# A change to a kernel

A Trainium2 kernel in raw Bass. Each change is traced through the code before it is run; then its result is given, and at the end why.

## The inputs

From the reference program:

~~~python
kernel_name = 'mk_audio_tower_d2_tok_audfeat2048_r4_8ef179'
~~~

The reference program's inputs, by name, type and shape:

~~~text
x: float32 [128, 96, 512]
L0_attn_wq: float32 [512, 512]
L0_attn_wk: float32 [128, 512]
L0_attn_wv: float32 [128, 512]
L0_attn_wo: float32 [512, 512]
L0_ffn_w1: float32 [1365, 512]
L0_ffn_w3: float32 [1365, 512]
L0_ffn_w2: float32 [512, 1365]
L1_attn_Wq: float32 [512, 512]
L1_attn_Wk: float32 [512, 128]
L1_attn_Wv: float32 [512, 128]
L1_attn_Wo: float32 [512, 512]
L1_ffn_gate_up_packed: int32 [2816, 64]
L1_ffn_gate_up_scales: float16 [4, 2816]
L1_ffn_down_packed: int32 [512, 176]
L1_ffn_down_scales: float16 [11, 512]
~~~

## The kernel

This version passes the check below. Parts that the changes do not touch are left out, as marked.

~~~python
import numpy as np
import concourse.bass as bass
from concourse import mybir
from contextlib import ExitStack
F32 = mybir.dt.float32
F16 = mybir.dt.float16
BF16 = mybir.dt.bfloat16
I32 = mybir.dt.int32
ALU = mybir.AluOpType
ACT = mybir.ActivationFunctionType
AX = mybir.AxisListType
def loop_pairs(eng, step, first, loop_from, loop_to, last):
# ... lines 13 to 19 left out
def wait(eng, sem, count):
    if not isinstance(count, int) or count > 0:
        eng.wait_ge(sem, count)
# ... lines 23 to 27 left out
def semaphores(nc, ctx, prefix):
    made = []
    def make(name):
        made.append(nc.alloc_semaphore(prefix + name))
        return made[-1]
    def end():
        nc.clear_and_free_semaphores(made)
        nc.all_engine_barrier()
    ctx.callback(end)
    return make
def inside(t, tiles):
    return not isinstance(t, int) or 0 <= t < tiles
def token_mixer(nc, x, ident_dram, h_dram, SEQS=128):
    C, T = x.shape[1] // 3, x.shape[2]
    P = 128
    B = P // C
    NT = T // P
    TILES = SEQS // B
    SCALE = float(C) ** -0.5
# ... lines 47 to 52 left out
    with ExitStack() as ctx:
        sb = lambda name, shape, dt: ctx.enter_context(nc.sbuf_tensor(name, shape, dt))
        sem = semaphores(nc, ctx, "")
# ... lines 56 to 104 left out
        FIRST, FROM, TO, LAST = -4, 4, (TILES - 3) // 2 * 2, TILES + 2
        VALUES_AT, TOKENS_AT, MAXIMA_AT = 6, 14, 10
        block = ctx.enter_context(nc.Block())
        @block.sync
        def _(sp):
            sp.dma_start(ident[:, :], ident_dram).then_inc(ident_in, 16)
            def load(t, u):
                if inside(t, TILES):
                    wait_alone(sp, sp_passed, xlo_done, t - 1)
                    for part in range(2):
                        sp.dma_start(xqk[u][:, part, :], x[bass.ds(t * B, B)][:, part * C:(part + 1) * C, :])\
                            .then_inc(qk_in[u], 16)
            def load_values(t, u):
                if inside(t, TILES):
                    wait_alone(sp, sp_passed, vt_ready, t - 1)
                    sp.dma_start(xv[u][:, :], x[bass.ds(t * B, B)][:, 2 * C:3 * C, :]).then_inc(v_in[u], 16)
            def store(t, u):
                if inside(t, TILES):
                    wait_alone(sp, sp_passed, htok_ready, t + 1)
                    sp.dma_start(h_dram[bass.ds(t * P, P), :], htok[u][:, :]).then_inc(stored[u], 16)
            def stack(t, u, b):
                if inside(t, TILES):
                    wait_alone(sp, sp_passed, xlo_done, t + 1)
                    wait_alone(sp, sp_passed, s2_ready, 8 * (t - 2) + 2 * b + 2)
                    c = slice(b * C, (b + 1) * C)
                    for g, (lo, hi) in enumerate(((0, 2), (0, 3), (1, 2))):
                        sp.dma_start(qk[u][g * C:(g + 1) * C, :, b, :],
                                     xs[u][c, lo:hi + 1:hi - lo, :]).then_inc(stacked[u][b], 16)
            def maxima(t, u):
                if inside(t, TILES):
                    wait_alone(sp, sp_passed, mrow_done, t + 1)
                    for part in range(2):
                        sp.dma_start(qk[u][KS + part:KS + part + 1, 0, :, :]
                                     .rearrange("o b (i t) -> o (b i) t", i=NT),
                                     mrow[:, part, :]).then_inc(mrow_in, 16)
            def step(k, u):
                n = 2 * k + u
                load(n + 4, u)
                load_values(n + 1, 1 - u)
                store(n - 2, u)
                stack(n + 2, u, 0)
                stack(n + 2, u, 1)
                maxima(n + 1, 1 - u)
                stack(n + 2, u, 2)
                stack(n + 2, u, 3)
            loop_pairs(sp, step, FIRST, FROM, TO, LAST)
            for u in range(2):
                sp.wait_ge(stored[u], 16 * (TILES // 2))
        @block.gpsimd
        def _(pool):
            def x_lo(t, u):
                if inside(t, TILES):
                    wait(pool, xhi_done, t + 1)
                    pool.tensor_tensor(xs[u][:, 1:4:2, :], xqk[u][:, :, :], xs[u][:, 0:4:2, :],
                                       ALU.subtract).then_inc(xlo_done, 1)
            def probs_lo(t, b):
                if inside(t, TILES):
                    wait(pool, phi_done, 8 * t + 2 * b + 1)
                    pool.tensor_tensor(plo[b][:, 1, :], prob[b][:, 1, :], phi[b][:, 1, :],
                                       ALU.subtract).then_inc(plo_pool, 1)
            def step(k, u):
                n = 2 * k + u
                for b in range(B):
                    if b == 1:
                        x_lo(n + 3, 1 - u)
                    probs_lo(n, b)
            loop_pairs(pool, step, FIRST, FROM, TO, LAST)
        @block.scalar
        def _(act):
            def x_hi(t, u, half):
                if inside(t, TILES):
                    wait(act, qk_in[u], 32 * (half + 1))
                    for b in range(B):
                        wait(act, stacked[u][b], 48 * half)
                    nc.scalar.copy(xs[u][:, 0:4:2, :], xqk[u][:, :, :]).then_inc(xhi_done, 1)
            def values_in(t, u):
                if inside(t, TILES):
                    wait(act, vt_ready, t + 1)
                    wait(act, pv_done, 4 * (t - 1))
                    if isinstance(t, int) and t < 2:
                        wait(act, ones_set, 6)
                    nc.scalar.copy(vhi[u][:, 1:NT, :, 0:C], vT[:, 1:NT, :].rearrange("p j (b c) -> p j b c", b=B))\
                        .then_inc(v_ready, 1)
                    nc.scalar.copy(v[u][:, :, 0:C], vT[:, 0, :].rearrange("p (b c) -> p b c", b=B))\
                        .then_inc(v_ready, 1)
            def exps(t, b, h):
                if inside(t, TILES):
                    wait(act, s2_ready, 8 * t + 2 * b + h + 1)
                    if h == 0:
                        wait(act, pv_done, 4 * (t - 1) + b + 1)
                    nc.scalar.activation(prob[b][:, 2 * h:2 * h + 2, :], s2[:, h, :, :], ACT.Exp,
                                         scale=SCALE).then_inc(exp_done, 1)
            def probs_hi(t, b, h):
                if inside(t, TILES):
                    tiles = slice(2, 4) if h else slice(1, 2)
                    wait(act, exp_done, 8 * t + 2 * b + h + 1)
                    nc.scalar.copy(phi[b][:, tiles, :], prob[b][:, tiles, :]).then_inc(phi_done, 1)
            def tokens_out(t, u, half):
                if inside(t, TILES):
                    wait(act, htr_done, t + 1)
                    wait(act, stored[u], 16 * half)
                    nc.scalar.copy(htok[u][:, :], bankB[:, :]).then_inc(htok_ready, 1)
            def step(k, u):
                n = 2 * k + u
                for b in range(B):
                    for h in range(2):
                        exps(n, b, h)
                        probs_hi(n, b, h)
                        if b == 1 and h == 0:
                            values_in(n, u)
                    if b == 0:
                        x_hi(n + 3, 1 - u, k + 1 + u)
                tokens_out(n - 1, 1 - u, k + (u - 1) // 2)
            loop_pairs(act, step, FIRST, FROM, TO, LAST)
        @block.vector
        def _(dve):
# ... lines 221 to 231 left out
            def probs_lo(t, b):
                if inside(t, TILES):
                    wait(dve, phi_done, 8 * t + 2 * b + 2)
                    nc.vector.tensor_tensor(plo[b][:, 2:4, :], prob[b][:, 2:4, :], phi[b][:, 2:4, :],
                                            ALU.subtract).then_inc(plo_done, 1)
            def values_lo(t, u):
                if inside(t, TILES):
                    wait(dve, v_ready, 2 * t + 2)
                    nc.vector.tensor_tensor(vlo[u][:, 1:NT, :, :], vT[:, 1:NT, :].rearrange("p j (b c) -> p j b c", b=B),
                                            vhi[u][:, 1:NT, :, 0:C], ALU.subtract).then_inc(vlo_done, 1)
            def maxima_parts(t):
                if inside(t, TILES):
# ... lines 244 to 247 left out
                    nc.vector.tensor_tensor(mrow[:, 1, :], bankA[0:SLOTS, 0:P], mrow[:, 0, :],
                                            ALU.subtract).then_inc(mrow_done, 1)
# ... lines 250 to 288 left out
        def _(pe):
# ... lines 290 to 317 left out
            def sum_values(t, u, q):
                if inside(t, TILES):
                    b, i = divmod(q, NT)
                    if i == 0:
                        wait(pe, plo_pool, 4 * t + b + 1)
                        wait(pe, plo_done, 4 * t + b + 1)
                        if b == 0:
                            wait(pe, vlo_done, t + 1)
                            wait(pe, mrow_done, min(t + 2, TILES) if isinstance(t, int) else t + 2)
# ... lines 327 to 329 left out
                    rows = slice(i * P, (i + 1) * P)
# ... lines 331 to 350 left out
            def step(k, u):
                n = 2 * k + u
                for g in range(SLOTS):
# ... lines 354 to 360 left out
                    if g == TOKENS_AT:
                        tokens(n - 1, 1 - u)
                    if g == MAXIMA_AT:
                        maxima(n + 1, 1 - u)
# ... lines 365 to 371 stand in the diff
    KT = DM // P
    G = HKV // 2
    DQ, DKV = R * HKV * D, HKV * D
    DALL = DQ + 2 * DKV
    NB = HKV * B * L
    SB = max(1, NB // 512)
    W = D + 1
    SCALE, EPS = float(D) ** -0.5, 1e-5
    with ExitStack() as ctx:
        sb = lambda name, shape, dt: ctx.enter_context(nc.sbuf_tensor(pre + name, shape, dt))
        sem = semaphores(nc, ctx, pre)
        ps = lambda name, shape, dt: ctx.enter_context(nc.psum_tensor(pre + name, shape, dt))
        pair = lambda name, shape, dt: [sb(f"{name}{i}", shape, dt) for i in range(2)]
        ident = sb("ident", [P, P], F32)
        ident16 = sb("ident16", [P, P], F16)
        select = sb("select", [96, P], BF16)
        bias = sb("bias", [96, NB], BF16)
# ... lines 389 to 394 stand in the diff
            cos = sb("cos", [P, 16], F32)
            sin = sb("sin", [P, 2, 8], F32)
            turned = sb("turned", [P, DQ + DKV], F32)
            crossed = sb("crossed", [P, DQ + DKV], F32)
            rot = sb("rot", [P, DQ + DKV], F32)
        hin, hres, hout = pair("hin", [P, DM], F32), pair("hres", [P, DM], F32), pair("hout", [P, DM], F32)
        stats, mv, rstd = pair("stats", [P, 6], F32), pair("mv", [P, 2], F32), pair("rstd", [P, 1], F32)
        veps = pair("veps", [P, 1], F32)
        xn = pair("xn", [P, DM], F32)
        xhi, xlo = pair("xhi", [P, KT, P], F16), pair("xlo", [P, KT, P], F16)
        qkv = pair("qkv", [P, DALL], F32)
        qs = sb("qs", [P, R, HKV, 2, D], F16)
        kp = sb("kp", [P, 2, HKV, 2, D], F16)
        v16, vrest = sb("v16", [P, DKV], F16), sb("vrest", [P, DKV], F32)
        vhi, vlo = pair("vhi", [P, HKV, B, W], F16), pair("vlo", [P, HKV, B, W], F16)
        qT = sb("qT", [P, 2, B, R, L], F16)
        kT = sb("kT", [P, 2, 2, B, G, L], F16)
        mx = sb("mx", [P, HKV * B], F32)
        shifted = sb("shifted", [P, NB], F32)
        prob = sb("prob", [P, HKV, B, L], F32)
        pThi, pTlo = sb("pThi", [P, HKV, P], F16), sb("pTlo", [P, HKV, P], F16)
        rden = sb("rden", [P, 2, G, B], F32)
        y = sb("y", [P, B, HKV, D], F32)
        yThi, yTlo = sb("yThi", [P, R, B, L], F16), sb("yTlo", [P, R, B, L], F16)
        bankA = ps("bankA", [P, 512], F32)
        bankB = ps("bankB", [P, 512], F32)
        bankC = ps("bankC", [P, 512], F32)
        bankD = ps("bankD", [P, 1024], F16)
        bankS = ps("bankS", [P, 1024], F32)
        bankO = ps("bankO", [P, 2, 512], F32)
# ... lines 425 to 431 stand in the diff
        stored = [sem(f"stored{i}") for i in range(2)]
        names = ("stats_done mv_done veps_done rstd_done xn_done xT_ready xhi_done xlo_done q_ready kv_ready "
                 "q_copied kv_copied turned_done crossed_done rot_done qhi_done qlo_done khi_done klo_done "
                 "v16_done vrest_done v_done qT_ready kT_ready qT_copied kT_act kT_dve s_ready max_done "
                 "shift_done exp_done pT_ready pThi_done pTlo_done o_ready rden_done y_done yT_ready "
                 "yThi_done yTlo_done z_ready out_done sp_passed pool_passed dve_passed").split()
        s = {n: sem(n) for n in names}
        FIRST, FROM, TO, LAST = -5, 4, (TILES - 5) // 2 * 2, TILES + 2
        block = ctx.enter_context(nc.Block())
        @block.sync
        def _(sp):
            consts = [(ident, "ident"), (ident16, "ident16"), (select, "select"), (bias, pre + "bias"),
                      (own, "own")]
            if rope:
                consts += [(cos, "cos"), (sin, "sin")]
            for dst, name in consts:
# ... lines 448 to 456 stand in the diff
                    sp.dma_start(hin[u][:, :], h_dram[bass.ds(t * P, P), :]).then_inc(h_in[u], 16)
            def load_residual(t, u):
                if inside(t, TILES):
                    wait_alone(sp, s["sp_passed"], s["out_done"], t - 1)
                    sp.dma_start(hres[u][:, :], h_dram[bass.ds(t * P, P), :]).then_inc(res_in[u], 16)
            def store(t, u):
                if inside(t, TILES):
                    wait_alone(sp, s["sp_passed"], s["out_done"], t + 1)
                    sp.dma_start(out_dram[bass.ds(t * P, P), :], hout[u][:, :]).then_inc(stored[u], 16)
            def step(k, u):
                n = 2 * k + u
                load(n + 5, 1 - u)
                store(n - 2, u)
                load_residual(n, u)
            loop_pairs(sp, step, FIRST, FROM, TO, LAST)
            for u in range(2):
                sp.wait_ge(stored[u], 16 * (TILES // 2))
        @block.gpsimd
        def _(pool):
            pool.wait_ge(c_in, 16 * (7 if rope else 5))
            pool.wait_ge(set_up, 8)
            def inverse_deviation(t, u):
                if inside(t, TILES):
                    wait(pool, s["veps_done"], t + 1)
                    pool.tensor_tensor(rstd[u][:, :], veps[u][:, :], minus_half[:, :], ALU.pow)\
                        .then_inc(s["rstd_done"], 1)
            def cross(t, u, part):
                if inside(t, TILES) and rope:
                    wait_alone(pool, s["pool_passed"], s[("q_copied", "kv_copied")[part]], t + 1)
                    if part == 0:
                        wait_alone(pool, s["pool_passed"], s["rot_done"], t)
                    cols = (slice(0, DQ), slice(DQ, DQ + DKV))[part]
                    n = (DQ, DKV)[part] // 16
                    src = qkv[u][:, cols].rearrange("p (h i e) -> p h i e", e=2, i=8)
                    dst = crossed[:, cols].rearrange("p (h i e) -> p h i e", e=2, i=8)
                    for e in range(2):
                        pool.tensor_tensor(dst[:, :, :, e], src[:, :, :, 1 - e],
                                           sin[:, e, :].unsqueeze(1).broadcast_to([P, n, 8]),
                                           ALU.mult).then_inc(s["crossed_done"], 1)
            def values(t, u):
                if inside(t, TILES):
                    wait_alone(pool, s["pool_passed"], s["kv_copied"], t + 1)
                    wait_alone(pool, s["pool_passed"], s["o_ready"], t - 1)
                    v = qkv[u][:, DQ + DKV:DALL]
                    spread = lambda a: a.rearrange("p (h d) -> p h d", h=HKV).unsqueeze(2)\
                        .broadcast_to([P, HKV, B, D])
                    mask = own[:, :].unsqueeze(1).unsqueeze(3).broadcast_to([P, HKV, B, D])
                    pool.tensor_copy(v16[:, :], v).then_inc(s["v16_done"], 1)
                    pool.tensor_tensor(vhi[u][:, :, :, 0:D], spread(v), mask, ALU.mult).then_inc(s["v_done"], 1)
                    wait_alone(pool, s["pool_passed"], s["v16_done"], t + 1)
                    pool.tensor_tensor(vrest[:, :], v, v16[:, :], ALU.subtract).then_inc(s["vrest_done"], 1)
                    wait_alone(pool, s["pool_passed"], s["vrest_done"], t + 1)
                    pool.tensor_tensor(vlo[u][:, :, :, 0:D], spread(vrest[:, :]), mask, ALU.mult)\
                        .then_inc(s["v_done"], 1)
            def step(k, u):
                n = 2 * k + u
                values(n + 1, 1 - u)
                inverse_deviation(n + 4, u)
                cross(n + 2, u, 0)
                cross(n + 2, u, 1)
            loop_pairs(pool, step, FIRST, FROM, TO, LAST)
        @block.scalar
# ... lines 519 to 526 stand in the diff
                    wait(act, s["qT_ready"], t + 1)
                    wait(act, s["s_ready"], t)
                    for f in range(2):
                        last = nc.scalar.copy(qT[:, f, :, :, :].rearrange("p b r q -> p r b q"),
                                              bankD[:, f * R * P:(f + 1) * R * P]
                                              .rearrange("p (r b q) -> p r b q", r=R, b=B))
                    last.then_inc(s["qT_copied"], 1)
            def copy_kT(t):
                if inside(t, TILES):
                    wait(act, s["kT_dve"], t + 1)
                    for j in range(G // 2, G):
                        rows = slice(j * P // G, (j + 1) * P // G)
                        last = nc.scalar.copy(kT[rows, :, :, :, j, :].rearrange("p a f b k -> p (a f b) k"),
                                              kTp[rows, :].rearrange("p (n k) -> p n k", k=L))
# ... lines 541 to 557 left out
            def copy_q(t, u):
                if inside(t, TILES):
# ... lines 560 to 562 left out
                    nc.scalar.copy(qkv[u][:, 0:DQ], bankB[:, 0:DQ]).then_inc(s["q_copied"], 1)
            def copy_kv(t, u):
                if inside(t, TILES):
                    wait(act, s["kv_ready"], t + 1)
                    nc.scalar.copy(qkv[u][:, DQ:DALL], bankC[:, 0:2 * DKV]).then_inc(s["kv_copied"], 1)
# ... lines 568 to 580 left out
            def qk_hi(t, u):
                if inside(t, TILES):
# ... lines 583 to 588 left out
                    src = rot if rope else qkv[u]
                    nc.scalar.copy(qs[:, :, :, 0, :], src[:, 0:DQ].rearrange("p (h r d) -> p r h d", h=HKV, r=R))\
                        .then_inc(s["qhi_done"], 1)
                    nc.scalar.copy(kp[:, 0, :, :, :], src[:, DQ:DQ + DKV].rearrange("p (h d) -> p h d", h=HKV)
                                   .unsqueeze(2).broadcast_to([P, HKV, 2, D])).then_inc(s["khi_done"], 1)
# ... lines 594 to 608 left out
        @block.vector
        def _(dve):
# ... lines 611 to 613 left out
            dve.wait_ge(c_in, 16 * (7 if rope else 5))
            for u in range(2):
                nc.vector.tensor_copy(vhi[u][:, :, :, D], own[:, :].unsqueeze(1).broadcast_to([P, HKV, B]))\
                    .then_inc(set_up, 1)
            dve.memset(vlo[0][:, :, :, D], 0.0)
            dve.memset(vlo[1][:, :, :, D], 0.0).then_inc(set_up, 1)
            dve.wait_ge(w_hi, 1)
# ... lines 621 to 627 stand in the diff
                    nc.vector.bn_stats(stats[u][:, :], hin[u][:, :]).then_inc(s["stats_done"], 1)
            def mean_variance(t, u):
                if inside(t, TILES):
                    wait_alone(dve, s["dve_passed"], s["stats_done"], t + 1)
                    nc.vector.bn_aggr(mv[u][:, :], stats[u][:, :]).then_inc(s["mv_done"], 1)
            def variance_eps(t, u):
                if inside(t, TILES):
                    wait(dve, s["mv_done"], t + 1)
                    nc.vector.tensor_scalar(veps[u][:, :], mv[u][:, 1:2], EPS, None, ALU.add)\
                        .then_inc(s["veps_done"], 1)
            def x_normalised(t, u):
                if inside(t, TILES):
                    wait(dve, s["rstd_done"], t + 1)
                    wait(dve, s["xT_ready"], t - 1)
                    nc.vector.tensor_scalar(xn[u][:, :], hin[u][:, :], mv[u][:, 0:1], rstd[u][:, :],
                                            ALU.subtract, ALU.mult).then_inc(s["xn_done"], 1)
            def copy_kT(t):
                if inside(t, TILES):
                    wait(dve, s["kT_ready"], t + 1)
                    wait(dve, s["s_ready"], t)
                    for j in range(G // 2):
                        rows = slice(j * P // G, (j + 1) * P // G)
# ... lines 650 to 672 left out
            def x_lo(t, u):
                if inside(t, TILES):
                    wait(dve, s["xhi_done"], t + 1)
                    nc.vector.tensor_tensor(xlo[u][:, :, :], bankA[:, :].rearrange("p (j n) -> p j n", j=KT),
                                            xhi[u][:, :, :], ALU.subtract).then_inc(s["xlo_done"], 1)
            def probs_lo(t):
                if inside(t, TILES):
                    wait(dve, s["pThi_done"], t + 1)
                    nc.vector.tensor_tensor(pTlo[:, :, :], bankS[:, 0:HKV * P].rearrange("p (h n) -> p h n", h=HKV),
                                            pThi[:, :, :], ALU.subtract).then_inc(s["pTlo_done"], 1)
# ... lines 683 to 720 left out
            def qk_lo(t, u):
                if inside(t, TILES):
                    wait(dve, s["qhi_done"], t + 1)
                    src = rot if rope else qkv[u]
                    nc.vector.tensor_tensor(qs[:, :, :, 1, :], src[:, 0:DQ].rearrange("p (h r d) -> p r h d", h=HKV, r=R),
                                            qs[:, :, :, 0, :], ALU.subtract).then_inc(s["qlo_done"], 1)
                    wait(dve, s["khi_done"], t + 1)
                    nc.vector.tensor_tensor(kp[:, 1, :, :, :], src[:, DQ:DQ + DKV].rearrange("p (h d) -> p h d", h=HKV)
                                            .unsqueeze(2).broadcast_to([P, HKV, 2, D]),
                                            kp[:, 0, :, :, :], ALU.subtract).then_inc(s["klo_done"], 1)
# ... lines 731 to 749 left out
                qk_lo(n + 2, u)
                x_lo(n + 3, 1 - u)
            loop_pairs(dve, step, FIRST, FROM, TO, LAST)
        @block.tensor
# ... lines 754 to 760 stand in the diff
                    wait(pe, s["qT_copied"], t)
                    for f in range(2):
                        for r in range(R):
                            at = (f * R + r) * P
# ... lines 765 to 772 left out
                            at = (a * 2 + f) * P
                            last = nc.tensor.transpose(kTp[:, at:at + P],
                                                       kp[:, a, f * G:(f + 1) * G, :, :]
                                                       .rearrange("p g e d -> p (g e d)"), ident16[:, :])
# ... lines 777 to 782 stand in the diff
                    for r in range(R):
                        hi, lo = (a[:, r, :, :].rearrange("p b q -> p (b q)") for a in (yThi, yTlo))
                        for a, w in ((hi, wo[0]), (hi, wo[1]), (lo, wo[0])):
                            last = nc.tensor.matmul(bankB[:, :], a, w[:, r, :], start=n == 0, stop=n == 3 * R - 1)
                            n += 1
                    last.then_inc(s["z_ready"], 1)
            def scores(t):
                if inside(t, TILES):
# ... lines 791 to 794 left out
                    for i in range(SB):
                        span = slice(i * NB // SB, (i + 1) * NB // SB)
                        nc.tensor.matmul(S[:, span], select[:, :], bias[:, span], start=True, stop=False)
# ... lines 798 to 813 left out
            def project(t, u, out, cols, done, free, used):
                if inside(t, TILES):
# ... lines 816 to 823 left out
                    last.then_inc(s[done], 1)
# ... lines 825 to 842 left out
            def transpose_y(t):
                if inside(t, TILES):
                    wait(pe, s["y_done"], t + 1)
                    wait(pe, s["xlo_done"], t + 4 if not isinstance(t, int) else min(t + 4, TILES))
# ... lines 847 to 850 left out
            def step(k, u):
# ... lines 852 to 855 left out
                project(n + 2, u, bankB[:, 0:DQ], slice(0, DQ), "q_ready", "out_done", n - 1)
                transpose_y(n - 1)
                project(n + 2, u, bankC[:, 0:2 * DKV], slice(DQ, DALL), "kv_ready", "kT_act", n + 2)
                transpose_probs(n)
# ... lines 860 to 908 stand in the diff
                                 (1.0, scales[:, i:i + 1])):
# ... lines 910 to 924 stand in the diff
        self.nc, self.packed, self.scales, self.targets = nc, packed, scales, targets
        self.chunks = [(which, j, c, min(CH, words.shape[1] - c)) for which, words in enumerate(packed)
                       for j in range(words.shape[0] // self.WORDS) for c in range(0, words.shape[1], CH)]
        self.slots = len(self.chunks) + 3
        sb = lambda name, shape, dt: ctx.enter_context(nc.sbuf_tensor("fw_" + name, shape, dt))
        sem = semaphores(nc, ctx, "fw_")
        self.const = const
# ... lines 932 to 935 left out
        self.scale = [sb(f"scale{i}", [P, CH], F16) for i in range(3)]
# ... lines 937 to 940 left out
        self.arrived = [sem(f"arrived{i}") for i in range(3)]
        self.masked, self.prepared, self.joined, self.scaled, self.summed, self.valued, self.high, self.low = (
            sem(n) for n in "masked prepared joined scaled summed valued high low".split())
    def views(self, n):
        which, j, c, cols = self.chunks[n]
        return ([t[:, j, c:c + cols] for t in self.targets[which]],
                lambda bufs: bufs[n % len(bufs)][:, 0:cols])
    def load_tables(self, sp):
        for table, name in ((self.masks, "fp4_masks"), (self.factors, "fp4_factors"), (self.biases, "fp4_biases")):
            sp.dma_start(table[:, :], self.const[name]).then_inc(self.tables_in, 16)
    def load(self, eng, n):
        if 0 <= n < len(self.chunks):
            which, j, c, cols = self.chunks[n]
            _, v = self.views(n)
            if n >= 3:
                eng.wait_ge(self.valued, n - 2)
            eng.dma_start(v(self.words), self.packed[which][j * self.WORDS:(j + 1) * self.WORDS, c:c + cols]
                          .unsqueeze(1).broadcast_to([self.WORDS, 8, cols])).then_inc(self.arrived[n % 3], 16)
            eng.dma_start(v(self.scale), self.scales[which][j:j + 1, c:c + cols].broadcast_to([128, cols]))\
                .then_inc(self.arrived[n % 3], 16)
    def vector_code(self, dve, n):
        if 0 <= n < len(self.chunks):
            _, v = self.views(n)
# ... lines 964 to 966 left out
            dve.wait_ge(self.arrived[n % 3], 32 * (n // 3 + 1))
            if n >= 2:
                dve.wait_ge(self.summed, n - 1)
            self.nc.vector.tensor_tensor(v(self.code), v(self.words), self.masks[:, 0:1].broadcast_to([128, cols]),
                                         ALU.bitwise_and).then_inc(self.masked, 1)
    def vector_sign(self, dve, n):
        if 0 <= n < len(self.chunks):
            _, v = self.views(n)
# ... lines 975 to 978 left out
    def vector_join(self, dve, n):
        if 0 <= n < len(self.chunks):
            _, v = self.views(n)
# ... lines 982 to 984 left out
    def vector_low(self, dve, n):
        if 0 <= n < len(self.chunks):
            (hi, lo), v = self.views(n)
            dve.wait_ge(self.high, n + 1)
            self.nc.vector.tensor_tensor(lo, v(self.value), hi, ALU.subtract).then_inc(self.low, 1)
    def scalar_prepare(self, act, n):
        if 0 <= n < len(self.chunks):
            _, v = self.views(n)
            code, signs = v(self.code), v(self.words)
# ... lines 994 to 1001 left out
            activation(v(self.value), code, ACT.Copy, scale=self.factors[:, 0:1]).then_inc(self.prepared, 1)
# ... lines 1003 to 1009 left out
    def scalar_high(self, act, n):
        if 0 <= n < len(self.chunks):
            (hi, _), v = self.views(n)
            act.wait_ge(self.valued, n + 1)
            self.nc.scalar.copy(hi, v(self.value)).then_inc(self.high, 1)
    def pool_value(self, pool, n):
        if 0 <= n < len(self.chunks):
            _, v = self.views(n)
            signs = v(self.words).bitcast(F32)
            pool.wait_ge(self.prepared, 4 * n + 4)
            pool.wait_ge(self.arrived[n % 3], 32 * (n // 3 + 1))
            pool.tensor_tensor(signs, signs, v(self.scale), ALU.mult).then_inc(self.scaled, 1)
            pool.wait_ge(self.joined, n + 1)
            pool.tensor_tensor(v(self.value), v(self.value), v(self.code).bitcast(F32), ALU.add)\
                .then_inc(self.summed, 1)
            pool.wait_ge(self.scaled, n + 1)
            pool.wait_ge(self.summed, n + 1)
            pool.tensor_tensor(v(self.value), v(self.value), signs, ALU.mult).then_inc(self.valued, 1)
def feed_forward(nc, pre, h_dram, out_dram, gate, up, down, scales, const, HID, rms_out, GROUPS=8,
                 beside=None):
    P, DM, GT = 128, 512, 512
    KT, NT = DM // P, GT // P
    MT = (HID + P - 1) // P
    rows = [min(P, HID - m * P) for m in range(MT)]
    EPS, RMS_EPS = 1e-5, 1e-6
    TILES = GROUPS * NT
    assert MT % 2
    def slot(n, m):
        full = [g for g in range(GROUPS) if not FROM <= g < TO]
        if beside is None or not isinstance(n, int) or n not in full:
            return None
        return full.index(n) * MT + m
    with ExitStack() as ctx:
        sb = lambda name, shape, dt: ctx.enter_context(nc.sbuf_tensor(pre + name, shape, dt))
        sem = semaphores(nc, ctx, pre)
# ... lines 1045 to 1057 left out
        c_in, set_up = sem("c_in"), sem("set_up")
# ... lines 1059 to 1063 left out
        FIRST, FROM, TO, LAST = -1, 2, (GROUPS - 1) // 2 * 2, GROUPS + 1
        parts_x = [(x, w) for x in (0, 1) for w in range(len(gate)) if x + w < 2]
        xparts, gparts = (xhi, xlo), (ghi, glo)
        block = ctx.enter_context(nc.Block())
# ... lines 1068 to 1070 left out
        def _(sp):
            sp.dma_start(ident[:, :], const["ident"]).then_inc(c_in, 16)
            if beside is not None:
                beside.load_tables(sp)
            def load(g, i):
                if inside(g, GROUPS):
                    t = NT * g + i
                    wait_alone(sp, s["sp_passed"], s["xn_done"], t - 1)
                    sp.dma_start(hin[i % 2][:, :], h_dram[bass.ds(t * P, P), :]).then_inc(h_in[i % 2], 16)
            def residual(g, i):
                if inside(g, GROUPS):
                    t = NT * g + i
                    wait_alone(sp, s["sp_passed"], s["out_done"], t - 1)
                    sp.dma_start(hres[i % 2][:, :], h_dram[bass.ds(t * P, P), :]).then_inc(res_in[i % 2], 16)
            def store(g, i):
                if inside(g, GROUPS):
                    t = NT * g + i
                    wait_alone(sp, s["sp_passed"], s["out_done"], t + 1)
                    sp.dma_start(out_dram[bass.ds(t * P, P), :], hout[i % 2][:, :]).then_inc(stored[i % 2], 16)
# ... lines 1090 to 1118 left out
        def _(pool):
            pool.wait_ge(set_up, 1)
            def inverse_deviation(g, i):
                if inside(g, GROUPS):
                    wait(pool, s["veps_done"], NT * g + i + 1)
                    pool.tensor_tensor(rstd[i % 2][:, :], veps[i % 2][:, :], minus_half[:, :], ALU.pow)\
                        .then_inc(s["rstd_done"], 1)
            def inverse_rms(g, i):
                if inside(g, GROUPS) and rms_out:
                    wait(pool, s["ms_done"], NT * g + i + 1)
                    pool.tensor_tensor(rinv[i % 2][:, :], ms[i % 2][:, :], minus_half[:, :], ALU.pow)\
                        .then_inc(s["rinv_done"], 1)
            def step(k, u):
                n = 2 * k + u
                for m in range(MT):
                    if m in down_at:
                        inverse_rms(n - 1, down_at.index(m))
                    q = slot(n, m)
                    if q is not None:
                        beside.pool_value(pool, q - 1)
                    if m + 3 in norm_at:
                        inverse_deviation(n + 1, norm_at.index(m + 3))
            loop_pairs(pool, step, FIRST, FROM, TO, LAST)
        @block.scalar
        def _(act):
            def gate_act(g, m, u):
                if inside(g, GROUPS):
# ... lines 1146 to 1148 left out
                    nc.scalar.activation(act_out[(m + u) % 2][0:rows[m], :], gu[(m + u) % 2][0][0:rows[m], :], ACT.Silu,
                                         scale=scales[0:rows[m], 0:1] if scales is not None else 1.0)\
# ... lines 1151 to 1190 left out
        def _(dve):
# ... lines 1192 to 1221 left out
            def x_normalised(g, i):
                if inside(g, GROUPS):
# ... lines 1224 to 1226 left out
                    nc.vector.tensor_scalar(xn[:, :], hin[u][:, :], mv[u][:, 0:1], rstd[u][:, :],
                                            ALU.subtract, ALU.mult).then_inc(s["xn_done"], 1)
            def x_lo(g, i, u):
                if inside(g, GROUPS):
                    wait(dve, s["xhi_done"], NT * g + i + 1)
                    nc.vector.tensor_tensor(xlo[u][:, :, i * P:(i + 1) * P], px[:, :].rearrange("p (j n) -> p j n", j=KT),
                                            xhi[u][:, :, i * P:(i + 1) * P], ALU.subtract).then_inc(s["xlo_done"], 1)
# ... lines 1234 to 1238 left out
            def output(g, i, half):
                if inside(g, GROUPS):
# ... lines 1241 to 1244 left out
                    nc.vector.scalar_tensor_tensor(hout[u][:, :], pz[u][:, :],
                                                   rinv[u][:, :] if rms_out else scales[:, 2:3], hres[u][:, :],
                                                   ALU.mult, ALU.add).then_inc(s["out_done"], 1)
# ... lines 1248 to 1276 left out
        def _(pe):
            pe.wait_ge(c_in, 16)
# ... lines 1279 to 1325 left out
def three_bf16(a):
    parts, rest = [], np.asarray(a, np.float64)
    for _ in range(3):
        part = rest.astype(np.float32).astype(np.dtype("bfloat16"))
        parts.append(part)
        rest = rest - part.astype(np.float64)
    return parts
def constants():
    P, L, B = 128, 32, 4
# ... lines 1335 to 1339 left out
    for pre, kv, d, slope in (("a0_", 8, 16, lambda h: 0.0), ("a1_", 4, 32, lambda h: np.float32(2 ** -0.5 * (2 ** -0.5) ** h))):
        table = np.zeros((96, 2, B, kv // 2, L), np.dtype("bfloat16"))
        for h in range(kv):
            full = np.where(k <= q, float(slope(h)) * (k - q) * float(d) ** 0.5, 0.0)
# ... lines 1344 to 1348 left out
        out[pre + "bias"] = table.reshape(96, -1)
# ... lines 1350 to 1356 left out
    angle = np.outer(np.arange(L, dtype=np.float32), inv).astype(np.float32)
# ... lines 1358 to 1361 left out
_X = "x"
_OUT = (128, 32, 512)
def audio_tower(nc, x, weights, const, out):
    P, TOKENS, DM = 128, 4096, 512
# ... lines 1366 to 1384 stand in the diff
        feed_forward(nc, "f1_", h[3], y, [w[:, :, 0:HID] for w in gu], [w[:, :, HID:] for w in gu], dn, None,
                     const, HID, True)
def kernel(**inputs):
    import concourse.bacc as bacc
# ... lines 1389 to 1392 left out
    layouts = {
        "qkv0": np.concatenate([a["L0_attn_wq"], a["L0_attn_wk"], a["L0_attn_wv"]], axis=0).T,
        "o0": rows_by_repeat(a["L0_attn_wo"].T, 8, 16),
        "w1": a["L0_ffn_w1"].T, "w3": a["L0_ffn_w3"].T, "w2": a["L0_ffn_w2"].T,
# ... lines 1397 to 1412 left out
~~~

## The check

Each version is built for the chip and then run in the instruction-level simulator with its race detector on. The run must end, and the outputs must be finite and agree with the reference within bounds. A version can fail by a data race, a semaphore race, a deadlock, NaN or inf, wrong values, a read of memory that it has not written, or a refusal by the build. The simulator fills memory that was never written with NaN and refuses most reads of bytes that still belong to an earlier tile.

## Change 1, to the kernel above

~~~diff
--- before.py
+++ after.py
@@ -365,7 +365,7 @@
                     if g == VALUES_AT:
                         values_transposed(n, u, k)
             loop_pairs(pe, step, FIRST, FROM, TO, LAST)
-def attention(nc, pre, h_dram, out_dram, wqkv_dram, wo_dram, const, HKV, D, rope, TILES=32):
+def attention(nc, pre, h_dram, out_dram, wqkv_dram, wo_dram, const, HKV, D, rope, TILES=32, prefetch=None):
     P, L, DM = 128, 32, 512
     R = 4
     B = P // L
@@ -389,6 +389,7 @@
         own = sb("own", [P, B], F32)
         minus_half = sb("minus_half", [P, 1], F32)
         wstage = sb("wstage", [P, KT * DALL], F32)
+        wostage = sb("wostage", [P, R * DM], F32)
         wqkv = [sb(f"wqkv{i}", [P, KT, DALL], F16) for i in range(2)]
         wo = [sb(f"wo{i}", [P, R, DM], F16) for i in range(2)]
         if rope:
@@ -425,7 +426,8 @@
         S = bankS[:, 0:NB]
         kTp = bankC[:, :].bitcast(F16)[:, 0:4 * P]
         O = bankO[:, :, 0:G * B * W].rearrange("p f (g b w) -> p f g b w", g=G, b=B)
-        c_in, w_in, w_hi, w_ready = sem("c_in"), sem("w_in"), sem("w_hi"), sem("w_ready")
+        c_in, w_in, wo_in = sem("c_in"), sem("w_in"), sem("wo_in")
+        w_hi, w_ready = sem("w_hi"), sem("w_ready")
         set_up = sem("set_up")
         h_in = [sem(f"h_in{i}") for i in range(2)]
         res_in = [sem(f"res_in{i}") for i in range(2)]
@@ -448,9 +450,10 @@
                 sp.dma_start(dst[:], const[name]).then_inc(c_in, 16)
             sp.dma_start(wstage[:, :].rearrange("p (j n) -> p j n", j=KT),
                          wqkv_dram.rearrange("(j p) n -> p j n", p=P)).then_inc(w_in, 16)
-            sp.wait_ge(w_ready, 1)
-            sp.dma_start(wstage[:, 0:R * DM].rearrange("p (r n) -> p r n", r=R),
-                         wo_dram.rearrange("(r p) n -> p r n", p=P)).then_inc(w_in, 16)
+            sp.dma_start(wostage[:, :].rearrange("p (r n) -> p r n", r=R),
+                         wo_dram.rearrange("(r p) n -> p r n", p=P)).then_inc(wo_in, 16)
+            if prefetch is not None:
+                prefetch(sp)
             def load(t, u):
                 if inside(t, TILES):
                     wait_alone(sp, s["sp_passed"], s["xn_done"], t - 1)
@@ -519,8 +522,8 @@
         def _(act):
             act.wait_ge(w_in, 16)
             nc.scalar.copy(wqkv[0][:, :, :], wstage[:, :].rearrange("p (j n) -> p j n", j=KT)).then_inc(w_hi, 1)
-            act.wait_ge(w_in, 32)
-            nc.scalar.copy(wo[0][:, :, :], wstage[:, 0:R * DM].rearrange("p (r n) -> p r n", r=R)).then_inc(w_hi, 1)
+            act.wait_ge(wo_in, 16)
+            nc.scalar.copy(wo[0][:, :, :], wostage[:, :].rearrange("p (r n) -> p r n", r=R)).then_inc(w_hi, 1)
             act.wait_ge(set_up, 8)
             def copy_qT(t):
                 if inside(t, TILES):
@@ -621,7 +624,7 @@
             nc.vector.tensor_tensor(wqkv[1][:, :, :], wstage[:, :].rearrange("p (j n) -> p j n", j=KT),
                                     wqkv[0][:, :, :], ALU.subtract).then_inc(w_ready, 1)
             dve.wait_ge(w_hi, 2)
-            nc.vector.tensor_tensor(wo[1][:, :, :], wstage[:, 0:R * DM].rearrange("p (r n) -> p r n", r=R),
+            nc.vector.tensor_tensor(wo[1][:, :, :], wostage[:, :].rearrange("p (r n) -> p r n", r=R),
                                     wo[0][:, :, :], ALU.subtract).then_inc(w_ready, 1)
             def row_stats(t, u):
                 if inside(t, TILES):
@@ -754,7 +757,7 @@
         def _(pe):
             pe.wait_ge(c_in, 16 * (7 if rope else 5))
             pe.wait_ge(set_up, 8)
-            pe.wait_ge(w_ready, 2)
+            pe.wait_ge(w_ready, 1)
             def transpose_qk(t):
                 if inside(t, TILES):
                     wait(pe, s["qlo_done"], t + 1)
@@ -777,6 +780,8 @@
                     last.then_inc(s["kT_ready"], 1)
             def project_out(t):
                 if inside(t, TILES):
+                    if isinstance(t, int) and t == 0:
+                        wait(pe, w_ready, 2)
                     wait(pe, s["yTlo_done"], t + 1)
                     wait(pe, s["q_copied"], t + 4 if not isinstance(t, int) else min(t + 4, TILES))
                     n = 0
@@ -860,49 +865,67 @@
                 transpose_x(n + 3, 1 - u)
                 project_out(n - 1)
             loop_pairs(pe, step, FIRST, FROM, TO, LAST)
-def ternary_weights(nc, sources, targets, scales, counts):
+def load_ternary(sp, sources, stage, arrived):
+    P = 128
+    for i, src in enumerate(sources):
+        K, M = src.shape
+        full = K // P
+        v = stage[i][:, :].rearrange("p (j n) -> p j n", n=M)
+        if K % P:
+            sp.dma_start(v[0:K % P, full, :], src[full * P:K, :]).then_inc(arrived[i], 16)
+        sp.dma_start(v[:, 0:full, :], src[0:full * P, :].rearrange("(j p) n -> p j n", p=P)).then_inc(arrived[i], 16)
+def ternary_weights(nc, sources, stage, arrived, targets, scales, counts):
     P = 128
     with ExitStack() as ctx:
         sb = lambda name, shape, dt: ctx.enter_context(nc.sbuf_tensor("tw_" + name, shape, dt))
         sem = semaphores(nc, ctx, "tw_")
-        N = max(t.shape[1] * t.shape[2] for t in targets)
-        w = [sb(f"w{i}", [P, N], F32) for i in range(3)]
-        below = sb("below", [P, N], F16)
+        sizes = [t.shape[1] * t.shape[2] for t in targets]
+        below = [sb(f"below{i}", [P, sizes[i]], F16) for i in range(3)]
+        signs = sb("signs", [P, max(sizes)], F16)
         ones = sb("ones", [P, P], F32)
         rows = sb("rows", [P, 3], F32)
+        last_rows = sb("last_rows", [P, 1], F32)
         bounds = sb("bounds", [P, 2, 3], F32)
         total = ctx.enter_context(nc.psum_tensor("tw_total", [P, 512], F32))
-        cleared, arrived = sem("cleared"), [sem(f"arrived{i}") for i in range(3)]
-        summed, totalled, bounded, below_done, done = (sem(n) for n in
-                                                       ("summed", "totalled", "bounded", "below_done", "done"))
+        cleared, summed, totalled, bounded, signed, below_done, below2_done, done = (
+            sem(n) for n in "cleared summed totalled bounded signed below_done below2_done done".split())
+        K, M = sources[2].shape
+        full, rest = K // P * M, K % P
+        flat = lambda t: t[:, :, :].rearrange("p j n -> p (j n)")
         block = ctx.enter_context(nc.Block())
-        sizes = [t.shape[1] * t.shape[2] for t in targets]
-        counts_in = []
-        @block.sync
-        def _(sp):
-            for i, (src, target) in enumerate(zip(sources, targets)):
-                K, M = src.shape
-                full = K // P
-                v = w[i][:, 0:sizes[i]].rearrange("p (j n) -> p j n", n=M)
-                if K % P:
-                    sp.wait_ge(cleared, 1)
-                    sp.dma_start(v[0:K % P, full, :], src[full * P:K, :]).then_inc(arrived[i], 16)
-                sp.dma_start(v[:, 0:full, :], src[0:full * P, :].rearrange("(j p) n -> p j n", p=P))\
-                    .then_inc(arrived[i], 16)
         @block.tensor
         def _(pe):
-            pe.wait_ge(summed, 3)
-            pe.wait_ge(cleared, 2)
-            nc.tensor.matmul(total[:, 0:3], ones[:, :], rows[:, :], start=True, stop=True).then_inc(totalled, 1)
+            pe.wait_ge(summed, 4)
+            pe.wait_ge(cleared, 1)
+            nc.tensor.matmul(total[:, 0:3], ones[:, :], rows[:, :], start=True, stop=False)
+            nc.tensor.matmul(total[:, 2:3], ones[0:rest, :], last_rows[0:rest, :], start=False, stop=True)\
+                .then_inc(totalled, 1)
+        @block.scalar
+        def _(act):
+            for i in range(2):
+                act.wait_ge(arrived[i], 16)
+                if i:
+                    act.wait_ge(summed, 1)
+                nc.scalar.activation(signs[:, 0:sizes[i]], stage[i][:, :], ACT.Abs, accum_out=rows[:, i:i + 1])\
+                    .then_inc(summed, 1)
+            act.wait_ge(bounded, 9)
+            for i in range(2):
+                act.wait_ge(summed, 4)
+                if i:
+                    act.wait_ge(below_done, i)
+                nc.scalar.activation(signs[:, 0:sizes[i]], stage[i][:, :], ACT.Sign, bias=bounds[:, 0, i:i + 1])\
+                    .then_inc(signed, 1)
+                act.wait_ge(signed, i + 1)
+                nc.scalar.activation(below[i][:, :], signs[:, 0:sizes[i]], ACT.Relu, scale=-1.0)\
+                    .then_inc(below_done, 1)
         @block.vector
         def _(dve):
-            K, M = sources[2].shape
-            dve.memset(w[2][:, (K // P) * M:sizes[2]], 0.0).then_inc(cleared, 1)
             dve.memset(ones[:, :], 1.0).then_inc(cleared, 1)
-            for i in range(3):
-                dve.wait_ge(arrived[i], 32 if sources[i].shape[0] % P else 16)
-                nc.vector.tensor_reduce(rows[:, i:i + 1], w[i][:, 0:sizes[i]], AX.X, ALU.add,
-                                        apply_absolute_value=True).then_inc(summed, 1)
+            dve.wait_ge(arrived[2], 32)
+            nc.vector.tensor_reduce(rows[:, 2:3], stage[2][:, 0:full], AX.X, ALU.add,
+                                    apply_absolute_value=True).then_inc(summed, 1)
+            nc.vector.tensor_reduce(last_rows[0:rest, :], stage[2][0:rest, full:full + M], AX.X, ALU.add,
+                                    apply_absolute_value=True).then_inc(summed, 1)
             dve.wait_ge(totalled, 1)
             for i in range(3):
                 for sign, to in ((0.5, bounds[:, 0, i:i + 1]), (-0.5, bounds[:, 1, i:i + 1]),
@@ -910,15 +933,18 @@
                     nc.vector.tensor_scalar(to, total[:, i:i + 1], 1.0 / counts[i], sign, ALU.mult, ALU.mult)\
                         .then_inc(bounded, 1)
             dve.wait_ge(bounded, 9)
-            for i in range(3):
-                if i:
-                    dve.wait_ge(done, i)
-                nc.vector.tensor_scalar(below[:, 0:sizes[i]], w[i][:, 0:sizes[i]], bounds[:, 1, i:i + 1], None,
-                                        ALU.is_lt).then_inc(below_done, 1)
-                dve.wait_ge(below_done, i + 1)
-                nc.vector.scalar_tensor_tensor(targets[i][:, :, :].rearrange("p j n -> p (j n)"),
-                                               w[i][:, 0:sizes[i]], bounds[:, 0, i:i + 1], below[:, 0:sizes[i]],
-                                               ALU.is_gt, ALU.subtract).then_inc(done, 1)
+            parts = ((slice(0, P), slice(0, full)), (slice(0, rest), slice(full, full + M)))
+            for n, (p, c) in enumerate(parts):
+                nc.vector.tensor_scalar(below[2][p, c], stage[2][p, c], bounds[p, 1, 2:3], None, ALU.is_lt)\
+                    .then_inc(below2_done, 1)
+            for i in (2, 0, 1):
+                if i == 2:
+                    dve.wait_ge(below2_done, 2)
+                else:
+                    dve.wait_ge(below_done, i + 1)
+                for p, c in parts if i == 2 else ((slice(0, P), slice(0, sizes[i])),):
+                    nc.vector.scalar_tensor_tensor(flat(targets[i])[p, c], stage[i][p, c], bounds[p, 0, i:i + 1],
+                                                   below[i][p, c], ALU.is_gt, ALU.subtract).then_inc(done, 1)
 class Fp4Weights:
     def __init__(self, nc, ctx, packed, scales, targets, const):
         P, self.WORDS, CH = 128, 16, 512
@@ -1366,19 +1392,25 @@
     h = [nc.dram_tensor(f"h{i}", (TOKENS, DM), F32, kind="Internal").ap() for i in range(4)]
     y = out.rearrange("b s d -> (b s) d")
     token_mixer(nc, x, const["ident"], h[0])
-    attention(nc, "a0_", h[0], h[1], weights["qkv0"], weights["o0"], const, 8, 16, True)
     with ExitStack() as outer:
+        sources = [weights[n] for n in ("w1", "w3", "w2")]
+        tern = [outer.enter_context(nc.sbuf_tensor(f"tern{i}", [P, (w.shape[0] + P - 1) // P, w.shape[1]], F16))
+                for i, w in enumerate(sources)]
+        scales = outer.enter_context(nc.sbuf_tensor("tern_scales", [P, 3], F32))
+        with ExitStack() as ctx:
+            stage = [ctx.enter_context(nc.sbuf_tensor(f"tern_stage{i}", [P, t.shape[1] * t.shape[2]], F32))
+                     for i, t in enumerate(tern)]
+            sem = semaphores(nc, ctx, "tern_")
+            arrived = [sem(f"arrived{i}") for i in range(3)]
+            attention(nc, "a0_", h[0], h[1], weights["qkv0"], weights["o0"], const, 8, 16, True,
+                      prefetch=lambda sp: load_ternary(sp, sources, stage, arrived))
+            ternary_weights(nc, sources, stage, arrived, tern, scales, [w.shape[0] * w.shape[1] for w in sources])
         HID = weights["gu"].shape[1] // 2
         gu = [outer.enter_context(nc.sbuf_tensor(f"gu{i}", [P, DM // P, 2 * HID], F16)) for i in range(2)]
         dn = [outer.enter_context(nc.sbuf_tensor(f"dn{i}", [P, HID // P, DM], F16)) for i in range(2)]
         with ExitStack() as ctx:
             fp4 = Fp4Weights(nc, ctx, (weights["gu"], weights["dn"]), (weights["gu_scales"], weights["dn_scales"]),
                              (gu, dn), const)
-            sources = [weights[n] for n in ("w1", "w3", "w2")]
-            tern = [ctx.enter_context(nc.sbuf_tensor(f"tern{i}", [P, (w.shape[0] + P - 1) // P, w.shape[1]], F16))
-                    for i, w in enumerate(sources)]
-            scales = ctx.enter_context(nc.sbuf_tensor("tern_scales", [P, 3], F32))
-            ternary_weights(nc, sources, tern, scales, [w.shape[0] * w.shape[1] for w in sources])
             feed_forward(nc, "f0_", h[1], h[2], [tern[0]], [tern[1]], [tern[2]], scales, const,
                          sources[0].shape[1], False, beside=fp4)
         attention(nc, "a1_", h[2], h[3], weights["qkv1"], weights["o1"], const, 4, 32, False)
~~~

### Trace

1. Hunks in order.
 - `attention` gains `prefetch`.
 - SBUF `wostage` [128, R*DM] F32 is new, 8192 bytes a partition.
 - Semaphore `wo_in` is new.
 - On sync, the `wo` load goes to `wostage` with no wait, followed by `prefetch(sp)`.
 - Scalar and vector read `wostage`.
 - PE starts at `w_ready` 1, and `project_out` at t == 0 waits for 2.
 - `load_ternary` fills `stage[0..2]` and raises `arrived[0..2]`.
 - `ternary_weights` is rewritten. Its tensors are `below[0..2]`, `signs`, `last_rows`, and `ones`, `rows`, `bounds` and PSUM `total` as before. Its semaphores are `cleared`, `summed`, `totalled`, `bounded`, `signed`, `below_done`, `below2_done`, `done`. Scalar work is added and the memset of the staged tail goes.
 - `audio_tower` allocates `tern`, `tern_scales` and the stages before `a0_`, with `tern` held to the end of `outer`.

2. Weight staging in attention. The removed `sp.wait_ge(w_ready, 1)` protected `wstage` from being overwritten by the `wo` load. That load now lands in `wostage[:, :]`, so nothing overwrites `wstage`. Scalar waits `w_in` 16, raises `w_hi` to 1, then waits `wo_in` 16 and copies `wo[0]`, `w_hi` 2. Vector subtracts after `w_hi` 1 and 2, and it has seen the DMA through scalar's wait. One DMA per semaphore means that 16 stands for all its data, as the Trainium skill's DMA page requires.

3. Could PE use `wo` before it is ready? `w_ready` is raised only by vector, first for `wqkv[1]`, then for `wo[1]`. A wait for 1 covers both `wqkv` halves. The `wo` matmuls are in `project_out(n - 1)`. Tile 0 arises at n = 1, in the unrolled head since FROM = 4, so t is an int there and `wait(pe, w_ready, 2)` is emitted. Tiles 1 to 31 follow on the same queue.

4. Prefetch. `load_ternary` uses sync only. w1 and w3 have K = 512, remainder 0, one DMA each, so `arrived[0]` and `arrived[1]` reach 16. w2 has K = HID; `dve.wait_ge(arrived[2], 32)` needs a nonzero remainder, and `rows = min(P, HID - m * P)` in the next stage suggests a partial last block. The inputs list gives `L0_ffn_w1` as [1365, 512], so HID is 1365. The two w2 DMAs write disjoint columns, 0:full and full:full+M. The stages are allocated before attention's tensors and outlive them, so there is no overlap. `arrived` is cleared only after `ternary_weights`, whose engines have waited for the full counts.

5. Space. In `a0_` the large tensors, with DALL = 768 and NB = 1024, come to about 107 KB plus small ones. Stages and `tern` depend on HID (about 99 KB with HID 1365). With that HID it is roughly 208,000 bytes against the about 212,800 usable ones, so it fits. `a1_` now also carries `tern`, but has no rope tensors and half the NB, and the f0 phase already held `tern`, `gu`, `dn` and the Fp4 buffers together.

6. Unwritten tail of `stage[2]`, partitions rest and above in the last block. The memset is gone. The readers are `stage[2][:, 0:full]`, `stage[2][0:rest, full:full + M]`, and `parts` with `slice(0, rest)`. None touches the tail. `tern[2]`'s tail is not written now either; whether the down matmul slices by `rows[m]` stands in left-out lines (1279 on). The printed `act_out[...][0:rows[m], :]` uses slices of that kind, but the deciding line is not shown.

7. Totals. PE waits `summed` 4 and `cleared` 1: `ones` is set, and both scalar sums and both vector sums are done. The first matmul [128 x 128] by [128 x 3] starts the group. The second adds `ones[0:rest]` times `last_rows[0:rest]` on column 2 of the same bank with `start=False`. Its bit is set, so it adds; the PSUM page gives that rule. `last_rows` beyond rest is never read. Vector reads `total` after `totalled` 1.

8. Scalar's first loop, run by hand. i = 0: wait `arrived[0]` 16, write `signs` and `rows[:, 0:1]`, `summed` += 1. i = 1: wait `arrived[1]` 16, `act.wait_ge(summed, 1)`, write `signs` again. Which increment meets that wait? At the same time vector waits for `arrived[2]` 32 and issues two reduces, each with `.then_inc(summed, 1)`. Nothing orders vector's increments against scalar's: the loads were prefetched during attention, so both engines begin together. If the vector reduce ends first, `summed` is 1 with scalar's first activation still running, and the wait on scalar passes for the wrong reason. The overwrite of `signs` by i = 1 is then guarded by nothing. Even where scalar's increment comes first, vector's increments are unordered with the wait at 1.

9. Does another line close this? `act.wait_ge(summed, 4)` comes only afterwards, and before vector's reduces there is only `cleared`, raised by vector itself, and `arrived[2]`. No line holds vector back until scalar has passed its wait. The waits for 4 (PE, and scalar's second loop) are on the full total, so they are unambiguous.

10. Second loop on scalar. `bounded` 9 comes from nine vector increments. Sign for i = 0 writes `signs`, `signed` 1; Relu waits `signed` 1, `below_done` 1; i = 1 waits `below_done` 1, then `signed` 2, then `below_done` 2. These are raised by scalar alone. Vector's own `below2_done` is a separate name, so `below_done` stays single-sourced. sign(x + 0.5m) is -1 for x below -0.5m, and Relu with scale -1 gives 1 there: the same as `is_lt`. Vector writes each target from disjoint ranges after `below2_done` 2 or `below_done` i + 1.

11. Operands. `signs` is sized by max(sizes) and `below[i]` by its own size. `rest` starts at partition 0. `bounds[p, 0, i:i + 1]` matches in partitions. PSUM is touched by PE and vector only, ordered by `totalled`.

12. Weighing. The values and the other orders trace correctly. The fault met first is the wait on `summed` at 1, which increments of scalar or of vector can meet, in any schedule as far as ordering goes; it is a semaphore race. The unordered double write of `signs` is its consequence and possible only in some schedules. A lesser risk is the unseen reading of `tern[2]`'s tail. The forecast is a semaphore race report in `ternary_weights`.

Verdict before the run: it fails with a semaphore race (chance of passing: 22 in 100).

### Result

The version failed with a semaphore race.

~~~text
SemaphoreRace: Activation (I-7501) waits for semaphore $104 tw_summed >= 1, which can be met by Activation (I-7498) (incremented it to 1) and also by DVE (I-7516) (incremented it to 2), DVE (I-7517) (incremented it to 3): on hardware the wait may pass after either.
~~~

## Trying a fix

Step 8 found it: Activation's I-7501 is `act.wait_ge(summed, 1)`, I-7498 scalar's own first sum, and DVE's I-7516 and I-7517 the two reduces. Scalar's sums need a semaphore that vector never raises; every wait for 4 must then be split or moved.

~~~diff
--- before.py
+++ after.py
@@ -888,6 +888,6 @@
         bounds = sb("bounds", [P, 2, 3], F32)
         total = ctx.enter_context(nc.psum_tensor("tw_total", [P, 512], F32))
-        cleared, summed, totalled, bounded, signed, below_done, below2_done, done = (
-            sem(n) for n in "cleared summed totalled bounded signed below_done below2_done done".split())
+        cleared, summed, abs_done, totalled, bounded, signed, below_done, below2_done, done = (
+            sem(n) for n in "cleared summed abs_done totalled bounded signed below_done below2_done done".split())
         K, M = sources[2].shape
         full, rest = K // P * M, K % P
@@ -896,5 +896,6 @@
         @block.tensor
         def _(pe):
-            pe.wait_ge(summed, 4)
+            pe.wait_ge(summed, 2)
+            pe.wait_ge(abs_done, 2)
             pe.wait_ge(cleared, 1)
             nc.tensor.matmul(total[:, 0:3], ones[:, :], rows[:, :], start=True, stop=False)
@@ -906,10 +907,10 @@
                 act.wait_ge(arrived[i], 16)
                 if i:
-                    act.wait_ge(summed, 1)
+                    act.wait_ge(abs_done, 1)
                 nc.scalar.activation(signs[:, 0:sizes[i]], stage[i][:, :], ACT.Abs, accum_out=rows[:, i:i + 1])\
-                    .then_inc(summed, 1)
+                    .then_inc(abs_done, 1)
             act.wait_ge(bounded, 9)
             for i in range(2):
-                act.wait_ge(summed, 4)
+                act.wait_ge(abs_done, 2)
                 if i:
                     act.wait_ge(below_done, i)
~~~

Only scalar raises `abs_done`, and its second increment follows the wait for 1, so that wait has one meaning. PE still waits for all four sums, 2 and 2, and scalar's second loop asks for a count that scalar reaches, so no deadlock arises. One more semaphore is taken. The main remaining risk is the unwritten tail of `tern[2]`, whose reader in the feed-forward stage is left out, and a second fault behind the first. Chance of passing: 77 in 100.

The patched version passed the check.

The run confirms that giving scalar's sums `abs_done` of their own clears the report and that the check finds no other fault behind it; the patched version was not run on a chip. The patch cures the ambiguity: no vector increment can meet scalar's waits on `abs_done`, and PE still waits for all four sums. It holds no engine back longer than the change intended, and gives up only one more semaphore.

## Why change 1 failed

The rule behind the message: a wait for at least a count must not be met by increments ordered neither after the wait nor after the increments that it counts. Before the change vector alone raised `summed`, and only PE waited on it, for the full 3.

On a chip the wait could pass early, but the printed code shows no harmed value. The two activations overlap only in `signs`, whose Abs contents nobody reads. Their sums go to separate columns of `rows`, and every consumer waits for the full 4. Chip outcome: not run.

The trace in hindsight. The forecast was right, and by the real cause; steps 8 and 9 decided it and hold. Step 3 rests on the left-out body of `loop_pairs`. Step 5 rests on the HID of 1365 that the inputs list gives. With it, the printed tensors of `a0_` give about 109,440 bytes and the stages with `tern` 99,312, together 208,752 before the smallest ones. The patched version has the same tensors, and its pass settles that the build accepts the space. It also keeps the uncleared tail of `stage[2]` and `tern[2]`, so step 6's doubt about left-out lines is settled for the simulator. Step 8 did not ask whether anything reads the overwritten `signs`; nothing does.

To carry over. When several sources increment one semaphore by 1 each, check every wait below the full total: an increment that is ordered neither after the wait nor after the increments that it counts can meet it. Waits for the full total are not ambiguous in this way.
